# A change to a kernel

A Trainium2 kernel in raw Bass. Each change is traced through the code before it is run; then its result is given, and at the end why.

## The inputs

The reference program's inputs, by name, type and shape:

~~~text
x: float32 [2, 1024, 256]
ctx_1024: float32 [2, 64, 256]
g_xattn: float32 [1]
g_ffn: float32 [1]
L0_xattn_Wq: float32 [256, 16, 64]
L0_xattn_bq: float32 [16, 64]
L0_xattn_Wk: float32 [256, 16, 64]
L0_xattn_bk: float32 [16, 64]
L0_xattn_Wv: float32 [256, 16, 64]
L0_xattn_bv: float32 [16, 64]
L0_xattn_Wo: float32 [16, 64, 256]
L0_xattn_bo: float32 [256]
L0_ffn_W_gate_router: float32 [256, 8]
L0_ffn_expert_bias: float32 [8]
L0_ffn_Wg: float32 [8, 256, 192]
L0_ffn_Wu: float32 [8, 256, 192]
L0_ffn_Wd: float32 [8, 192, 256]
L0_ffn_Wg_s: float32 [256, 192]
L0_ffn_Wu_s: float32 [256, 192]
L0_ffn_Wd_s: float32 [192, 256]
~~~

## The kernel

This version passes the check below. Parts that the changes do not touch are left out, as marked.

~~~python
from contextlib import ExitStack
import concourse.bass as bass
from concourse import mybir
F32 = mybir.dt.float32
F32R = mybir.dt.float32r
I32 = mybir.dt.int32
U32 = mybir.dt.uint32
ALU = mybir.AluOpType
ACT = mybir.ActivationFunctionType
AX_X = mybir.AxisListType.X
P = 128
B, SEQ, D = 2, 1024, 256
# ... lines 13 to 17 left out
E, F = 8, 192
# ... lines 19 to 22 left out
T = TOKENS // P
TB = SEQ // P
TOPK = 2
SLOT_TILES = (TOKENS * TOPK + E * (P - 1)) // P
Q = SLOT_TILES + 1
RING = 4
TURNS = 2
# ... lines 30 to 37 left out
PLANE = 4
# ... lines 39 to 44 left out
def flamingo_layer(nc, x, ctx_kv, g_xattn, g_ffn, Wq, bq, Wk, bk, Wv, bv, Wo, bo,
                   W_router, expert_bias, Wg, Wu, Wd, Wg_s, Wu_s, Wd_s, out):
    stack = ExitStack()
    with stack:
        def sb(name, shape, dt=F32):
            return stack.enter_context(nc.sbuf_tensor(name, shape, dt))
# ... lines 51 to 57 left out
        plane = [AB_free[:, k, 1, :].rearrange("p (t d) -> p t d", d=D) for k in range(TOPK)]
# ... lines 59 to 99 left out
        xn2 = sb("xn2", [P, KEEP, ROW])
        xn2T_hi = [sb(f"xn2T_hi{q}", [P, KC, P], F32R) for q in range(2)]
        xn2T_lo = [sb(f"xn2T_lo{q}", [P, KC, P], F32R) for q in range(2)]
        tanh_g = sb("tanh_g", [P, F])
        gate_act = sb("gate_act", [P, F])
        hid = sb("hid", [P, 2 * P])
        late_hid = sb("late_hid", [P, T, F])
        hT_hi, hT_lo = pT_lo[:, 0:2, :], pT_lo[:, 2, :]
        iota_e = sb("iota_e", [P, E])
        iota_q = sb("iota_q", [P, Q])
        base_tiles = sb("base_tiles", [P, E])
        upper_f = late_hid[:, 0, 0:P]
        upper = sb("upper", [P, P], F32R)
        ones_r = sb("ones_r", [P, P], F32R)
        before = sb("before", [P, E, E])
        expert_b = sb("expert_b", [P, E])
        exp_neg = sb("exp_neg", [P, T, E])
        choice = sb("choice", [P, 4, E])
        top = sb("top", [P, 4, E])
        top_e = sb("top_e", [P, 4, E], U32)
        pair_row = sb("pair_row", [P, T])
        hot = sb("hot", [P, T, TOPK, E])
        hot_val = sb("hot_val", [P, T, TOPK, E])
        mask = sb("mask", [P, T, E], F32R)
        carry = sb("carry", [P, E], F32R)
        slot_i = sb("slot_i", [P, T, TOPK], I32)
        score = sb("score", [P, T, E])
        picked = sb("picked", [P, T, TOPK])
        weight = sb("weight", [P, T, TOPK])
        den = sb("den", [P, T])
        count_i = sb("count_i", [P, E], I32)
        start_prod = sb("start_prod", [P, E, E])
        start_f = sb("start_f", [P, E])
        gap = sb("gap", [P, E])
        tile_e = sb("tile_e", [P, Q])
        tile_gap = sb("tile_gap", [1, Q, E])
        tile_off = sb("tile_off", [1, Q])
# ... lines 137 to 143 stand in the diff
        sct_idx = [sb(f"sct_idx{k}", [P, 1], I32) for k in range(2 * RING)]
        y_sb = [probs[:, k * D:(k + 1) * D] for k in range(RING)]
        xg = [probs[:, RING * D + k * ROW:RING * D + (k + 1) * ROW] for k in range(RING - 1)]
        xg.append(pT_hi[:, :, :].rearrange("p c s -> p (c s)")[:, 0:ROW].bitcast(F32))
        fold = ExitStack()
        def fb(name, shape, dt=F32):
            return fold.enter_context(nc.sbuf_tensor(name, shape, dt))
        Wk_sb = fb("Wk_sb", [P, KC, H * DH])
        Wq_sb = fb("Wq_sb", [P, KC, H * DH])
        Wv_sb = fb("Wv_sb", [P, KC, H * DH])
        Wo_sb = fb("Wo_sb", [P, HP, D])
        WqT = fb("WqT", [P, HP, D])
        ctx_sb = fb("ctx_sb", [P, D])
        ctxT = fb("ctxT", [P, KC, P])
        bias_rows = fb("bias_rows", [3 * HP, P])
        bias_cols = fb("bias_cols", [P, 3 * HP])
        vT = fb("vT", [P, HP, B, P])
        raw_sh = fb("raw_sh", [P, KC, 2 * F + E])
        raw_ds = fb("raw_ds", [FH, 2, D])
        fold.close()
        W_hi = sb("W_hi", [P, E * KC, 2 * F], F32R)
        W_lo = sb("W_lo", [P, E * KC, 2 * F], F32R)
        raw_buf = [sb(f"raw_buf{q}", [P, 4 * D]) for q in range(2)]
        raw_w = [r[:, 0:KC * 2 * F].rearrange("p (k f) -> p k f", k=KC) for r in raw_buf]
        raw_d = [r[:, :].rearrange("p (e k d) -> p e k d", k=2, d=D) for r in raw_buf]
        Wd_hi, Wd_lo = [AB[:, 0, :, :].rearrange("p x (c d) -> p (x c) d", d=D) for AB in (AB_hi, AB_lo)]
        CHUNKS = T // 2
        bank = [stack.enter_context(nc.psum_tensor(f"bank{i}", [P, 512], F32)) for i in range(2, 8)]
        scores_ps = stack.enter_context(nc.psum_tensor("scores_ps", [P, HK], F32))
        pT_ps = bank[0:2]
        att_ps, xT_ps, h_ps, hy_ps = bank[2], bank[3], bank[4], bank[5]
        route = bank[5]
# ... lines 176 to 182 stand in the diff
        late_ps = [[att_ps, scores_ps[:, 0:512], scores_ps[:, 512:1024]][z % 3] if z < NB else sum_ps[z - NB] for z in range(T)]
        diag = [late_hid[:, n, 0:P] for n in range(2 * (T - NB))]
        gT_ps = [bank[3], bank[2]]
        eh_ps = [bank[4], scores_ps[:, 0:512]]
        ehT_ps = [bank[5], scores_ps[:, 512:1024]]
        ey_ps = [bank[0], bank[1]]
        rows_dram = nc.dram_tensor("rows_dram", [(PAD_TILE + 1) * P, ROW], F32, kind="Internal").ap()
        routed_dram = nc.dram_tensor("routed_dram", [TOPK * TOKENS, D], F32, kind="Internal").ap()
        ld_ctx = sem("ld_ctx")
        ld_k = [sem(f"ld_k{g}") for g in range(2)]
        ld_q = [sem(f"ld_q{g}") for g in range(2)]
        ld_x = [sem(f"ld_x{n}") for n in range(3)]
        ld_v = sem("ld_v")
        v_done = sem("v_done")
        ld_o = sem("ld_o")
        ld_misc = sem("ld_misc")
        zeroed = sem("zeroed")
        ld_sh = sem("ld_sh")
        ld_d = [sem("ld_d0"), sem("ld_d1")]
        pool_held = sem("pool_held")
        const_route = sem("const_route")
        route_step = sem("route_step")
        upper_done = sem("upper_done")
        mask_done = sem("mask_done")
        payload_done = sem("payload_done")
        rank_ps_done = sem("rank_ps_done")
        slot_done = sem("slot_done")
        carry_done = sem("carry_done")
        count_ps_done = sem("count_ps_done")
        pad_ready = sem("pad_ready")
        rows_put = [sem(f"rows_put{r}") for r in range(KEEP)]
        pads_put = sem("pads_put")
        filled = [sem(f"filled{s}") for s in range(REGION - FIRST + 1)]
        tile_row_done = sem("tile_row_done")
        tile_src_done = sem("tile_src_done")
        wd_hi_done = sem("wd_hi_done")
        wd_lo_done = sem("wd_lo_done")
# ... lines 220 to 234 left out
        plane0_loaded = [sem(f"plane0_loaded{c}") for c in range(T // PLANE)]
        plane1_loaded = [sem(f"plane1_loaded{c}") for c in range(T // PLANE)]
# ... lines 237 to 240 left out
        chunk_turns_done = sem("chunk_turns_done")
# ... lines 242 to 308 left out
        def token_loop(step, between=lambda t: None, first=1):
            for t in range(first, T):
                between(t)
                step(t, t % 2)
        def expert_loop(eng, step):
            turns = (SLOT_TILES - 5 - 2 * RING) // (TURNS * RING)
            for j in range(-4, 2 * RING):
                step(j, j % (TURNS * RING), None)
            with eng.Fori(0, turns) as i:
                for k in range(TURNS * RING):
                    step(TURNS * RING * (i + 1) + k, k, i)
            for j in range(TURNS * RING * (turns + 1), SLOT_TILES + 2):
# ... lines 321 to 327 left out
        def in_tiles(j):
            return not isinstance(j, int) or 0 <= j < SLOT_TILES
# ... lines 330 to 333 left out
        def after(eng, s, n):
            if not isinstance(n, int) or n > 0:
# ... lines 336 to 340 left out
        def load_plane(eng, k, t, n, loaded):
            rows = routed_dram[t * TOPK * P:(t + n) * TOPK * P, :].rearrange("(t p k) d -> p t k d", p=P, k=TOPK)
            eng.dma_start(plane[k][:, t:t + n, :], rows[:, :, k, :]).then_inc(loaded, 16)
        def fill_first(eng):
            eng.wait_ge(pad_ready, 3)
            eng.dma_start(rows_dram[PAD_TILE * P:(PAD_TILE + 1) * P, :], pad_rows[:, :]).then_inc(pads_put, 16)
            for e in range(E):
                area = rows_dram[e * REGION * P:(e * REGION + FIRST) * P, :]
                eng.dma_start(area.rearrange("(p r) d -> p r d", r=FIRST),
                              pad_rows[:, :].unsqueeze(1).to_broadcast([P, FIRST, ROW])).then_inc(filled[0], 16)
        def fill_next(eng, s):
            areas = rows_dram[0:PAD_TILE * P, :].rearrange("(e s p) d -> s p e d", s=REGION, p=P)
            eng.dma_start(areas[FIRST - 1 + s], pad_rows[:, :].unsqueeze(1).to_broadcast([P, E, ROW])).then_inc(filled[s], 16)
        block = stack.enter_context(nc.Block())
        @block.sync
        def _(sp):
# ... lines 357 to 361 left out
            for j, b_in in enumerate((bq, bk, bv)):
# ... lines 363 to 380 left out
            fill_first(sp)
            sp.wait_ge(B_done, HP)
            sp.wait_ge(wsh_done, 1)
            sp.wait_ge(wsh_hi_done, 2)
            for e in range(E):
                q = e % 2
                after(sp, w_lo_done, e - 1)
                for half, W in enumerate((Wg, Wu)):
                    sp.dma_start(raw_w[q][:, :, half * F:(half + 1) * F],
                                 W[e:e + 1, :, :].rearrange("o (k p) f -> p (o k) f", p=P)).then_inc(raw_loaded[q], 16)
            for n in range(4):
                if n < 2:
                    sp.wait_ge(w_lo_done, E - 1 + n)
                else:
                    sp.wait_ge(wd_lo_done, 2 * (n - 1))
                sp.dma_start(raw_d[n % 2][:, :, 0, :], Wd[2 * n:2 * n + 2, 0:FA, :].rearrange("e p d -> p e d")).then_inc(ld_d[n % 2], 16)
                for p in range(2):
                    sp.dma_start(raw_d[n % 2][p * FB:(p + 1) * FB, :, 1, :],
                                 Wd[2 * n:2 * n + 2, FA:F, :].rearrange("e p d -> p e d")).then_inc(ld_d[n % 2], 16)
                if n == 1:
                    for s in range(1, REGION - FIRST + 1):
                        fill_next(sp, s)
            src_regs = [sp.alloc_register(f"src{r}") for r in range(RING)]
            sources = []
            turns = []
            def turn_values(row):
                return [sp.value_load(row[:, r:r + 1], min_val=16, max_val=16 * (SLOT_TILES // RING + 1))
                        for r in range(RING)]
            sp.wait_ge(tile_src_done, 1)
            for r in range(KEEP):
                sp.wait_ge(rows_put[r], 16 * TOPK * T // KEEP)
            sp.wait_ge(pads_put, 16)
            def expert_step(j, k, i):
                n = j + RING
                if k % RING == 0 and in_tiles(n):
                    sp.load(src_regs, tile_src[0:1, bass.ds(n, RING)])
                    sources[:] = [sp.snap(r, min_val=0, max_val=PAD_TILE * P) for r in src_regs]
# ... lines 418 to 432 stand in the diff
                        sp.wait_ge(late_added, NB)
                    load_plane(sp, k, c * PLANE, PLANE, (plane1_loaded if k else plane0_loaded)[c])
            for c in range(4, NB // 2):
                sp.wait_ge(plane1_added, 2 * (c + 1))
                store(sp, c)
            for r in range(RING):
                sp.wait_ge(scattered[r], 16 * len(range(r, SLOT_TILES, RING)))
            sp.wait_ge(out_stored, 16 * (T // 2))
        @block.gpsimd
        def _(pool):
            nc.gpsimd.memset(ident[:, :], 0.0).then_inc(const_step, 1)
            nc.gpsimd.memset(minus_half[:, :], -0.5).then_inc(const_step, 1)
            nc.gpsimd.memset(eps_col[:, :], LN_EPS).then_inc(const_step, 1)
            nc.gpsimd.memset(minus_one[:, :], -1.0).then_inc(const_step, 1)
            nc.gpsimd.memset(half_row[:, :], 0.5).then_inc(const_half, 1)
            pool.wait_ge(const_step, 4)
            nc.gpsimd.affine_select(out=ident[:, :], in_=ident[:, :], compare_op=ALU.not_equal, fill=1.0,
                                    base=0, pattern=[[-1, P]], channel_multiplier=1).then_inc(const_step, 1)
            for c in range(2):
                nc.gpsimd.memset(prob[c][:, :], 0.0).then_inc(zeroed, 1)
            pool.wait_ge(const_step, 5)
            pool.wait_ge(zeroed, 2)
            nc.gpsimd.memset(vT[:, :, :, :], 0.0).then_inc(zeroed, 1)
            nc.gpsimd.iota(iota_e[:, :], [[1, E]], base=0, channel_multiplier=0,
                           allow_small_or_imprecise_dtypes=True).then_inc(const_route, 1)
            nc.gpsimd.iota(base_tiles[:, :], [[REGION, E]], base=0, channel_multiplier=0,
                           allow_small_or_imprecise_dtypes=True).then_inc(const_route, 1)
            nc.gpsimd.iota(iota_q[:, :], [[1, Q]], base=0, channel_multiplier=0,
                           allow_small_or_imprecise_dtypes=True).then_inc(const_route, 1)
            nc.gpsimd.memset(xn2[:, :, D:ROW], 0.0).then_inc(pad_ready, 1)
            nc.gpsimd.memset(pad_rows[:, :], 0.0).then_inc(pad_ready, 1)
            pool.wait_ge(pad_ready, 2)
            nc.gpsimd.iota(pair_row[:, :], [[TOPK * P, T]], base=0, channel_multiplier=TOPK,
                           allow_small_or_imprecise_dtypes=True).then_inc(const_route, 1)
            nc.gpsimd.memset(pad_rows[:, D + TOPK:D + TOPK + 1], FAR).then_inc(pad_ready, 1)
            nc.gpsimd.iota(before[:, :, :], [[-1, E], [1, E]], base=0, channel_multiplier=0,
# ... lines 469 to 472 left out
            nc.gpsimd.memset(ones_r[:, :].bitcast(F32), 1.0).then_inc(const_route, 1)
            nc.gpsimd.memset(upper_f, 1.0).then_inc(const_route, 1)
            pool.wait_ge(const_route, 9)
            nc.gpsimd.affine_select(out=upper_f, in_=upper_f, compare_op=ALU.is_gt, fill=0.0,
                                    base=0, pattern=[[1, P]], channel_multiplier=-1).then_inc(const_route, 1)
            def norm_factors(b):
                ts = slice(*NORMS[b])
                pool.wait_ge(mv1_done, NORMS[b][1])
                nc.gpsimd.tensor_scalar(ve1[:, ts], mv1[:, ts, 1], LN_EPS, None, ALU.add).then_inc(ln1_step, 1)
# ... lines 482 to 484 left out
                nc.gpsimd.tensor_tensor(shift1[:, ts], mv1[:, ts, 0], rstd1[:, ts], ALU.mult).then_inc(ln1_step, 1)
                pool.wait_ge(ln1_step, 4 * b + 3)
                nc.gpsimd.tensor_scalar(shift1[:, ts], shift1[:, ts], -1.0, 1.0, ALU.mult, ALU.add).then_inc(ln1_step, 1)
# ... lines 488 to 498 left out
            def hidden(v):
# ... lines 500 to 502 left out
                nc.gpsimd.tensor_tensor(gate_act[:, :], tanh_g[:, :], late_hid[:, v, :], ALU.mult).then_inc(gact_done, 1)
                pool.wait_ge(gact_done, v + 1)
                nc.gpsimd.tensor_tensor(late_hid[:, v, :], gate_act[:, :], late_hid[:, v + 1, :], ALU.mult).then_inc(hid_done, 1)
# ... lines 506 to 514 left out
            def put_tile(t, pair=range(TOPK)):
# ... lines 516 to 519 left out
            def second_norm(w):
                pool.wait_ge(mv2_done, w + 1)
                after(pool, xn2_done, w)
                nc.gpsimd.tensor_tensor(ve2[:, :], mv2[:, 1:2], eps_col[:, :], ALU.add).then_inc(ln2_step, 1)
                nc.gpsimd.tensor_tensor(neg_mean2[:, :], mv2[:, 0:1], minus_one[:, :], ALU.mult).then_inc(ln2_step, 1)
# ... lines 525 to 527 left out
                nc.gpsimd.tensor_tensor(shift2[:, :], neg_mean2[:, :], rstd2[:, :], ALU.mult).then_inc(ln2_step, 1)
            def step(t, q):
# ... lines 530 to 539 left out
                if inside(m):
                    pool.wait_ge(inv_done, m + 1)
                    pr = prob[1 - q][:, :].rearrange("p (h k) -> p h k", k=KV)
                    nc.gpsimd.tensor_tensor(pr, pr, row_inv[:, :].unsqueeze(2).to_broadcast([P, H, KV]),
                                            ALU.mult).then_inc(norm_done, 1)
# ... lines 545 to 565 left out
            token_loop(step, between, first=-3)
# ... lines 567 to 569 left out
            def late_add(z):
                pool.wait_ge(late_read, z + 1)
                nc.gpsimd.tensor_tensor(x_sb[:, z, :], late_out[:, z, :], x_sb[:, z, :], ALU.add).then_inc(late_added, 1)
            def expert_step(j, k, i):
                s = j - 2
                ks = (k - 2) % RING
                if in_tiles(s):
                    pool.wait_ge(ycopy_done, s + 1)
                    pool.sem_inc(pool_held, 1)
                    nc.gpsimd.indirect_dma_start(routed_dram[:, :], bass.IndirectOffsetOnAxis(ap=sct_idx[(k - 2) % (2 * RING)][:, 0:1], axis=0),
                                                 y_sb[ks][:, :], None, bounds_check=TOPK * TOKENS - 1,
                                                 oob_is_err=False).then_inc(scattered[ks], 16)
                if isinstance(j, int):
# ... lines 583 to 586 left out
        def _(act):
            def norm_x(n):
                for b, (a, _) in enumerate(NORMS):
# ... lines 590 to 624 left out
            def high_x(u):
                act.wait_ge(xT_done, u + 1)
                after(act, scores_done, u - 1)
                nc.scalar.activation(xnT_hi[u % 2][:, :, :], xT_ps[:, 0:D].rearrange("p (k s) -> p k s", k=KC),
# ... lines 629 to 661 left out
            def second_norm(w):
                act.wait_ge(ln2_step, 4 * w + 4)
                after(act, rows_put[w % KEEP], 16 * TOPK * (w // KEEP))
                nc.scalar.activation(xn2[:, w % KEEP, D + TOPK:D + TOPK + 1], pair_row[:, w:w + 1], ACT.Copy)
# ... lines 666 to 688 left out
            def high_xn2(w, q):
                act.wait_ge(x2T_done, w + 1)
                after(act, h_done, w - 1)
                nc.scalar.activation(xn2T_hi[q][:, :, :], xT_ps[:, 0:D].rearrange("p (k s) -> p k s", k=KC),
# ... lines 693 to 740 left out
            def expert_step(j, k, i):
# ... lines 742 to 748 left out
                if isinstance(j, int) and j == -1:
# ... lines 750 to 755 left out
                if isinstance(j, int) and j == SLOT_TILES:
                    late_hidden(NB)
                    late_hidden(NB + 1)
                if isinstance(j, int) and j == SLOT_TILES + 1:
# ... lines 760 to 769 left out
                n = j - (SLOT_TILES - 2 * (T - NB) + 1) if isinstance(j, int) else -1
# ... lines 771 to 787 left out
        def _(dve):
            dve.wait_ge(ctxT_ps, 1)
            nc.vector.tensor_copy(ctxT[:, :, :], bank[0][:, 0:KC * P].rearrange("p (k s) -> p k s", k=KC)).then_inc(ctxT_done, 1)
            nc.vector.tensor_scalar(bias_cols[:, 0:HP], bank[0][:, 256:256 + HP], DH ** -0.5 / D, None, ALU.mult).then_inc(ctxT_done, 1)
            nc.vector.tensor_copy(bias_cols[:, HP:3 * HP], bank[0][:, 256 + HP:256 + 3 * HP]).then_inc(ctxT_done, 1)
            dve.wait_ge(ctxT_done, 3)
            for j in range(HP // 2):
                dve.wait_ge(wqT_ps, j + 1)
                nc.vector.tensor_reduce(q_sum[:, 2 * j:2 * j + 2], bank[j][:, :].rearrange("p (c d) -> p c d", c=2),
                                        AX_X, ALU.add).then_inc(q_sum_done, 1)
                dve.wait_ge(q_sum_done, j + 1)
                nc.vector.scalar_tensor_tensor(out=q_beta[:, 2 * j:2 * j + 2], in0=q_sum[:, 2 * j:2 * j + 2],
                                               scalar=-DH ** -0.5 / D, in1=bias_cols[:, 2 * j:2 * j + 2],
                                               op0=ALU.mult, op1=ALU.add).then_inc(q_beta_done, 1)
            dve.wait_ge(zeroed, 2)
            for g in range(NG):
                dve.wait_ge(kv_ps, g + 1)
                for p in range(2):
                    rows = slice(64 * p, 64 * p + 64)
                    nc.vector.tensor_tensor(kT[g][rows, :, p, :], bank[4 + g][rows, :].rearrange("q (c s) -> q c s", c=GC),
                                            bias_cols[rows, HP + g * GC:HP + (g + 1) * GC].unsqueeze(2).to_broadcast([64, GC, P]),
                                            ALU.add).then_inc(kv_done, 1)
# ... lines 810 to 823 left out
            def finish_v(g):
# ... lines 825 to 827 left out
                for p in range(2):
                    rows = slice(64 * p, 64 * p + 64)
                    nc.vector.tensor_tensor(vT[rows, pairs, :, 64 * p:64 * p + 64],
                                            bank[4 + g][rows, :].rearrange("q (c b k) -> q c b k", b=B, k=KV),
                                            bias_cols[rows, 2 * HP + g * GC:2 * HP + (g + 1) * GC].unsqueeze(2).unsqueeze(3)
                                            .to_broadcast([64, GC, B, KV]), ALU.add).then_inc(kv_done, 1)
            def B_low(pairs):
                dve.wait_ge(gates_done, 2)
                for c in pairs:
                    dve.wait_ge(B_hi_done, c + 1)
                    nc.vector.scalar_tensor_tensor(out=B_lo[:, :, c, :],
                                                   in0=B_BANKS[c][:, :].rearrange("p (b d) -> p b d", b=B),
                                                   scalar=tgate[:, 0:1], in1=B_hi[:, :, c, :].bitcast(F32),
                                                   op0=ALU.mult, op1=ALU.subtract).then_inc(B_done, 1)
            dve.wait_ge(const_step, 5)
            steps = [0]
            def chain(ins):
                steps[0] += 1
                ins.then_inc(route_step, 1)
                dve.wait_ge(route_step, steps[0])
            def choose(b):
# ... lines 849 to 851 left out
                first = e_at[:, 0:g * TOPK].rearrange("p (t k) -> p t k", k=TOPK)
                dve.wait_ge(logit_done, z)
                chain(nc.vector.tensor_scalar(part, exp_neg[:, a:z, :], 1.0, None, ALU.add))
                chain(nc.vector.reciprocal(part, part))
                chain(nc.vector.tensor_tensor(choice[:, 0:g, :], part,
                                              expert_b[:, :].unsqueeze(1).to_broadcast([P, g, E]), ALU.add))
                for t in range(g):
                    largest = nc.vector.max(top[:, t, :], choice[:, t, :])
                chain(largest)
                for t in range(g):
                    index = nc.vector.max_index(top_e[:, t, :], top[:, t, :], choice[:, t, :])
                chain(index)
                nc.vector.tensor_tensor(first[:, :, 0], top_e[:, 0:g, 0], top_e[:, 0:g, 1], ALU.min)
                chain(nc.vector.tensor_tensor(first[:, :, 1], top_e[:, 0:g, 0], top_e[:, 0:g, 1], ALU.max))
                chain(nc.vector.tensor_tensor(hot[:, a:z, :, :], iota_e[:, :].unsqueeze(1).unsqueeze(1).to_broadcast([P, g, TOPK, E]),
                                              first.unsqueeze(3).to_broadcast([P, g, TOPK, E]), ALU.is_equal))
                r = a % KEEP
                n = min(g, KEEP - r)
                after(dve, rows_put[(z - 1) % KEEP], 16 * TOPK * ((z - 1) // KEEP))
                put = nc.vector.tensor_copy(xn2[:, r:r + n, D:D + TOPK], first[:, 0:n, :])
                if n < g:
                    put = nc.vector.tensor_copy(xn2[:, 0:g - n, D:D + TOPK], first[:, n:g, :])
                put.then_inc(payload_done, 1)
                with nc.allow_low_precision(reason="sums of zeros and ones"):
                    nc.vector.tensor_reduce(mask[:, a:z, :], hot[:, a:z, :, :].rearrange("p t k e -> p t e k"),
                                            AX_X, ALU.add).then_inc(mask_done, 1)
            def place(b, last=False):
                a, z = BATCHES[b]
                g = z - a
                rank = rank_at[:, 0:g * E].rearrange("p (t e) -> p t e", e=E)
                dve.wait_ge(rank_ps_done, b + 1)
                chain(nc.vector.tensor_tensor(hot_val[:, a:z, :, :], hot[:, a:z, :, :],
                                              rank.unsqueeze(2).to_broadcast([P, g, TOPK, E]), ALU.mult))
                with nc.allow_low_precision(reason="row numbers, whole and under 2 ** 15"):
                    nc.vector.tensor_reduce(slot_i[:, a:z, :], hot_val[:, a:z, :, :], AX_X, ALU.add).then_inc(slot_done, 1)
                if last:
                    return
                dve.wait_ge(mask_done, b + 1)
                chain(nc.vector.tensor_reduce(part_ps, mask[:, a:z, :].bitcast(F32).rearrange("p t e -> p e t"), AX_X, ALU.add))
                nc.vector.tensor_tensor(carry[:, :], part_ps, carry[:, :].bitcast(F32), ALU.add).then_inc(carry_done, 1)
                dve.wait_ge(carry_done, b + 2)
            def tables():
                chain(nc.vector.tensor_scalar(count_i[:, :], count_ps, float(P - 1), None, ALU.add))
                chain(nc.vector.tensor_scalar(count_i[:, :], count_i[:, :], P.bit_length() - 1, None, ALU.logical_shift_right))
                chain(nc.vector.tensor_copy(ctiles_ps, count_i[:, :]))
                chain(nc.vector.tensor_tensor(tiles_ps, ctiles_ps, base_tiles[:, :], ALU.subtract))
                chain(nc.vector.tensor_tensor(start_prod[:, :, :], before[:, :, :],
                                              tiles_ps.unsqueeze(1).to_broadcast([P, E, E]), ALU.mult))
                chain(nc.vector.tensor_reduce(start_f[:, :], start_prod[:, :, :], AX_X, ALU.add))
                chain(nc.vector.tensor_tensor(end_ps, tiles_ps, start_f[:, :], ALU.add))
                nc.vector.tensor_scalar(gap[:, :], tiles_ps, -1.0, float(REGION), ALU.mult, ALU.add)
                chain(nc.vector.tensor_tensor(cmp_ps, iota_q[:, :].unsqueeze(2).to_broadcast([P, Q, E]),
                                              end_ps.unsqueeze(1).to_broadcast([P, Q, E]), ALU.is_ge))
                chain(nc.vector.tensor_tensor(tile_gap[:, :, :], cmp_ps[0:1, :, :],
                                              gap[0:1, :].unsqueeze(1).to_broadcast([1, Q, E]), ALU.mult))
                chain(nc.vector.tensor_reduce(tile_off[:, :], tile_gap[:, :, :], AX_X, ALU.add))
# ... lines 908 to 920 stand in the diff
                nc.vector.scalar_tensor_tensor(out=gate_act[:, :], in0=tanh_g[:, :], scalar=1.0, in1=h_ps[:, 0:F],
                                               op0=ALU.add, op1=ALU.mult).then_inc(gact_done, 1)
                dve.wait_ge(gact_done, v + 1)
                nc.vector.tensor_tensor(late_hid[:, v, :], gate_act[:, :], h_ps[:, F:2 * F], ALU.mult).then_inc(hid_done, 1)
            def stacked_low(low, high, ps):
                nc.vector.tensor_tensor(low, ps[:, 0:P], high[:, 0, :].bitcast(F32), ALU.subtract)
                return nc.vector.tensor_tensor(high[FB:P, 1, :], ps[FB:P, P:2 * P], high[FB:P, 1, :].bitcast(F32), ALU.subtract)
            def low_xn2(w, q):
                dve.wait_ge(x2T_hi_done, w + 1)
                nc.vector.tensor_tensor(xn2T_lo[q][:, :, :], xT_ps[:, 0:D].rearrange("p (k s) -> p k s", k=KC),
                                        xn2T_hi[q][:, :, :].bitcast(F32), ALU.subtract).then_inc(x2T_lo_done, 1)
            def second_norm(t):
                dve.wait_ge(att_done, t + 1)
                dve.wait_ge(xn_done, t + 1)
                nc.vector.tensor_tensor(x_sb[:, t, :], att_ps[:, 0:D], x_sb[:, t, :], ALU.add).then_inc(x2_done, 1)
                dve.wait_ge(x2_done, t + 1)
                after(dve, mv2_done, t)
                nc.vector.bn_stats(stats2[:, :], x_sb[:, t, :]).then_inc(stats2_done, 1)
                dve.wait_ge(stats2_done, t + 1)
                after(dve, ln2_step, 4 * t)
                nc.vector.bn_aggr(mv2[:, :], stats2[:, :]).then_inc(mv2_done, 1)
            by_head = scores_ps[:, :].rearrange("p (h k) -> p h k", k=KV)
            def low_x(u):
                dve.wait_ge(xT_hi_done, u + 1)
                nc.vector.tensor_tensor(xnT_lo[u % 2][:, :, :], xT_ps[:, 0:D].rearrange("p (k s) -> p k s", k=KC),
                                        xnT_hi[u % 2][:, :, :].bitcast(F32), ALU.subtract).then_inc(xT_lo_done, 1)
            def low_p(t):
                for h in range(2):
                    dve.wait_ge(pT_hi_done, 2 * t + h + 1)
                    nc.vector.tensor_tensor(pT_lo[:, 4 * h:4 * h + 4, :], pT_ps[h][:, :].rearrange("p (c s) -> p c s", c=4),
                                            pT_hi[:, 4 * h:4 * h + 4, :].bitcast(F32), ALU.subtract).then_inc(pT_lo_done, 1)
            def sum_rows(m):
                dve.wait_ge(exp_done, m + 1)
                after(dve, inv_done, m)
                nc.vector.tensor_reduce(row_sum[:, :], prob[m % 2][:, :].rearrange("p (h k) -> p h k", k=KV),
                                        AX_X, ALU.add).then_inc(sum_done, 1)
                dve.wait_ge(sum_done, m + 1)
                after(dve, norm_done, m)
                nc.vector.reciprocal(row_inv[:, :], row_sum[:, :]).then_inc(inv_done, 1)
            def max_rows(u):
                dve.wait_ge(scores_done, u + 1)
                after(dve, sub_done, u)
                nc.vector.tensor_reduce(row_max[:, :], by_head, AX_X, ALU.max).then_inc(max_done, 1)
            def subtract(u):
                dve.wait_ge(max_done, u + 1)
                after(dve, pT_done, 2 * u - 2)
                nc.vector.tensor_tensor(prob[u % 2][:, :].rearrange("p (h k) -> p h k", k=KV), by_head,
                                        row_max[:, :].unsqueeze(2).to_broadcast([P, H, KV]),
                                        ALU.subtract).then_inc(sub_done, 1)
            def step(t, q):
# ... lines 971 to 973 left out
                for b, (_, z) in enumerate(BATCHES[:MOVED]):
# ... lines 975 to 993 left out
                for b, (_, z) in enumerate(BATCHES):
# ... lines 995 to 1004 left out
            chain(nc.vector.tensor_scalar(before[:, :, :], before[:, :, :], 0.0, None, ALU.is_lt))
# ... lines 1006 to 1020 left out
            B_low([2])
            subtract(1)
            B_low([3, 4])
            low_x(2)
            sum_rows(1)
            low_p(0)
            B_low([5, 6, 7])
            max_rows(2)
            subtract(2)
            second_norm(0)
            token_loop(step)
            place(4)
            choose(5)
            low_xn2(T - 1, (T - 1) % 2)
            hidden(T - 2)
            place(5)
            choose(6)
            dve.wait_ge(count_ps_done, 1)
            place(6, last=True)
            tables()
            hidden(T - 1)
            for n in (2, 3):
                part = slice(4 * n, 4 * n + 4)
                dve.wait_ge(wd_hi_done, n + 1)
                nc.vector.tensor_tensor(Wd_lo[:, part, :], raw_d[n % 2][:, :, :, :].rearrange("p e k d -> p (e k) d"),
                                        Wd_hi[:, part, :].bitcast(F32), ALU.subtract).then_inc(wd_lo_late, 1)
            def scores_again():
                chain(nc.vector.tensor_scalar(score[:, :, :], exp_neg[:, :, :], 1.0, None, ALU.add))
                chain(nc.vector.reciprocal(score[:, :, :], score[:, :, :]))
            def pick():
                chain(nc.vector.tensor_tensor(hot_val[:, :, :, :], hot[:, :, :, :],
                                              score[:, :, :].unsqueeze(2).to_broadcast([P, T, TOPK, E]), ALU.mult))
                chain(nc.vector.tensor_reduce(picked[:, :, :], hot_val[:, :, :, :], AX_X, ALU.add))
            def weigh():
                chain(nc.vector.tensor_tensor(den[:, :], picked[:, :, 0], picked[:, :, 1], ALU.add))
                chain(nc.vector.tensor_scalar(den[:, :], den[:, :], ROUTE_EPS, None, ALU.add))
                chain(nc.vector.reciprocal(den[:, :], den[:, :]))
# ... lines 1058 to 1068 stand in the diff
                                        ALU.logical_shift_left).then_inc(chunk_turns_done, 1)
            def add_low(c):
                dve.wait_ge(plane0_loaded[c], 16)
                for t in range(c * PLANE, (c + 1) * PLANE):
                    nc.vector.scalar_tensor_tensor(out=x_sb[:, t, :], in0=plane[0][:, t, :], scalar=weight[:, t, 0:1],
                                                   in1=x_sb[:, t, :], op0=ALU.mult, op1=ALU.add).then_inc(plane0_added, 1)
            def expert_step(j, k, i):
                n, d = j + 1, j - 1
                kn, kx = (k + 1) % RING, (k + 1) % 2
                ki = (k + 1) % (2 * RING)
                if isinstance(j, int) and j == 4:
                    scores_again()
                if isinstance(j, int) and j == 5:
# ... lines 1082 to 1089 stand in the diff
                                            xnT_hi[kx][:, :, :].bitcast(F32), ALU.subtract).then_inc(gT_lo_done, 1)
                if in_tiles(j):
                    dve.wait_ge(esilu_done, j + 1)
                    after(dve, ehT_done, j)
                    nc.vector.tensor_tensor(hid[:, 0:F], gate_act[:, :], eh_ps[k % 2][:, F:2 * F], ALU.mult)
                    nc.vector.tensor_tensor(hid[:, F:2 * P], gate_act[:, FA:F], eh_ps[k % 2][:, F + FA:2 * F], ALU.mult).then_inc(ehid_done, 1)
                if in_tiles(n):
                    after(dve, scattered[kn], 16 * ring_turn(j, k, i, 1 - RING))
                    nc.vector.scalar_tensor_tensor(out=sct_idx[ki][:, :], in0=xg[kn][:, D:D + 1], scalar=tile_e[:, bass.ds(n, 1)],
                                                   in1=xg[kn][:, D + TOPK:D + TOPK + 1], op0=ALU.not_equal,
                                                   op1=ALU.add).then_inc(sct_idx_done, 1)
                if isinstance(j, int) and j == SLOT_TILES:
                    dve.wait_ge(late_added, NB)
                    dve.wait_ge(weights_done, 1)
                    add_low(0)
                if in_tiles(d):
                    dve.wait_ge(ehT_hi_done, d + 1)
                    stacked_low(hT_lo, hT_hi, ehT_ps[kx]).then_inc(ehT_lo_done, 1)
            expert_loop(dve, expert_step)
            for c in range(NB // PLANE):
                if c:
                    add_low(c)
                dve.wait_ge(plane1_loaded[c], 16)
                for t in range(c * PLANE, (c + 1) * PLANE):
                    dve.wait_ge(plane0_added, t + 1)
                    nc.vector.scalar_tensor_tensor(out=x_sb[:, t, :], in0=plane[1][:, t, :], scalar=weight[:, t, 1:2],
                                                   in1=x_sb[:, t, :], op0=ALU.mult, op1=ALU.add).then_inc(plane1_added, 1)
        @block.tensor
        def _(pe):
            pe.wait_ge(const_step, 5)
            pe.wait_ge(ld_ctx, 16 * 4)
            for k in range(KC):
                nc.tensor.transpose(bank[0][:, k * P:(k + 1) * P], ctx_sb[:, k * P:(k + 1) * P], ident[:, :])
            nc.tensor.transpose(bank[0][:, 256:256 + 3 * HP], bias_rows[:, :], ident[0:3 * HP, 0:3 * HP]).then_inc(ctxT_ps, 1)
            pe.wait_ge(ctxT_done, 3)
            def project(W_sb, loaded):
                for g in range(NG):
# ... lines 1127 to 1176 left out
            def split_product(out_ap, a_hi, a_lo, b_hi, b_lo, first, last):
                nc.tensor.matmul(out_ap, a_hi, b_hi, start=first, stop=False)
# ... lines 1179 to 1214 left out
            def count(tiles, done):
                mm = nc.tensor.matmul(count_ps, ones_r[:, :], carry[:, :], start=True, stop=False)
                for t in tiles:
                    mm = nc.tensor.matmul(count_ps, ones_r[:, :], mask[:, t, :], start=False, stop=t == tiles[-1])
                mm.then_inc(done, 1)
            def rank(b):
# ... lines 1221 to 1224 left out
                nc.tensor.matmul(rank_at[:, 0:g * E], upper[:, :], mask[:, a:z, :].rearrange("p t e -> p (t e)"),
                                 start=True, stop=False, skip_group_check=True)
                for n in range(1, g):
                    nc.tensor.matmul(rank_at[:, n * E:g * E], ones_r[:, :], mask[:, a:z - n, :].rearrange("p t e -> p (t e)"),
                                     start=False, stop=False, skip_group_check=True)
                nc.tensor.matmul(rank_at[:, 0:g * E], ones_r[:, :], carry[:, :].unsqueeze(1).to_broadcast([P, g, E]),
                                 start=False, stop=True, skip_group_check=True).then_inc(rank_ps_done, 1)
            def transpose_xn2(w):
                pe.wait_ge(xn2_done, w + 1)
                pe.wait_ge(xT_lo_done, min(w + 4, T))
                for k in range(KC):
                    mm = nc.tensor.transpose(xT_ps[:, k * P:(k + 1) * P], xn2[:, w % KEEP, k * P:(k + 1) * P], ident[:, :])
# ... lines 1237 to 1249 left out
            def transpose_x(u):
# ... lines 1251 to 1253 left out
                for k in range(KC):
                    mm = nc.tensor.transpose(xT_ps[:, k * P:(k + 1) * P], xn[u % 2][:, k * P:(k + 1) * P], ident[:, :])
# ... lines 1256 to 1275 left out
            def step(t, q):
# ... lines 1277 to 1284 left out
                for b, (_, z) in enumerate(BATCHES):
                    if z + 2 == t and b != 3:
                        rank(b)
                if inside(w) and t < T - 2:
                    transpose_xn2(w)
                if inside(t):
                    attention(t)
                if t == T - 3:
                    rank(3)
                if t >= T - 2:
                    transpose_xn2(w)
            pe.wait_ge(A_done, 4)
            transpose_x(0)
            pe.wait_ge(A_done, 6)
            project(Wv_sb, [(ld_v, 16)] * NG)
            pe.wait_ge(A_done, KC * FOLD_JOBS)
            scores(0)
            transpose_x(1)
            fold_v([0, 1])
            scores(1)
            transpose_x(2)
            fold_v([2, 3, 4, 5])
            pe.wait_ge(B_done, 2)
            transpose_p(0)
            fold_v([6, 7])
            scores(2)
            attention(0)
            token_loop(step, between)
            rank(4)
            shared_up(T - 2, T % 2)
            pe.wait_ge(pT_lo_done, 2 * T)
            late_transpose(0)
            late_transpose(1)
            transpose_xn2(T - 1)
            pe.wait_ge(x2_done, T)
            late_down(0)
            rank(5)
            shared_up(T - 1, (T - 1) % 2)
            late_transpose(2)
            late_down(1)
# ... lines 1325 to 1331 stand in the diff
                late_down(z - 1)
            late_down(NB - 1)
            pe.wait_ge(tile_row_done, 1)
            pe.wait_ge(w_lo_done, E)
            pe.wait_ge(hid_done, T)
            row_regs = [[pe.alloc_register(f"row{q}_{r}") for r in range(RING)] for q in range(TURNS)]
            def expert_step(j, k, i):
                n, y, d = j + 1, j - 2, j - 1
                kn, kr = (k + 1) % RING, k % RING
                if in_tiles(y):
                    y_row = pe.snap(row_regs[(k - 2) // RING % TURNS][(k - 2) % RING], min_val=0, max_val=KC * (E - 1))
                if in_tiles(j):
                    h_row = pe.snap(row_regs[k // RING % TURNS][kr], min_val=0, max_val=KC * (E - 1))
                if isinstance(j, int) and 0 <= j <= 2:
                    pe.wait_ge(late_read, NB - 2 + j)
                if isinstance(j, int) and j == 1:
                    pe.wait_ge(wd_lo_done, 4)
                    pe.wait_ge(wd_lo_late, 2)
                if in_tiles(n):
                    after(pe, gathered[kn], 16 * (ring_turn(j, k, i, 1) + 1))
                    after(pe, gT_lo_done, n - 1)
                    for c in range(KC):
                        mm = nc.tensor.transpose(gT_ps[(k + 1) % 2][:, c * P:(c + 1) * P], xg[kn][:, c * P:(c + 1) * P], ident[:, :])
                    mm.then_inc(gT_done, 1)
                if in_tiles(j):
                    pe.wait_ge(gT_lo_done, j + 1)
                    after(pe, ehid_done, j - 1)
                    for c in range(KC):
                        mm = split_product(eh_ps[k % 2][:, 0:2 * F], xnT_hi[k % 2][:, c, :], xnT_lo[k % 2][:, c, :],
                                           W_hi[:, bass.ds(h_row + c, 1), :], W_lo[:, bass.ds(h_row + c, 1), :],
                                           c == 0, c == KC - 1)
                    mm.then_inc(eh_done, 1)
                if kr == RING - 1 and in_tiles(n):
                    q = (k + 1) // RING % TURNS
                    pe.load(row_regs[q], tile_row[0:1, bass.ds(n, RING)])
                if isinstance(j, int) and j == SLOT_TILES:
                    late_transpose(NB)
                    late_transpose(NB + 1)
                if isinstance(j, int) and j == SLOT_TILES + 1:
# ... lines 1371 to 1392 left out
            for z in range(NB, T):
                pe.wait_ge(plane0_loaded[z // PLANE], 16)
                tail_sum(z, diag[2 * (z - NB)], plane[0][:, z, :])
            for z in range(NB, T):
                pe.wait_ge(plane1_loaded[z // PLANE], 16)
# ... lines 1398 to 1401 left out
def kernel(**inputs):
# ... lines 1403 to 1408 left out
    for name in _INS:
        a = _np.ascontiguousarray(inputs[name])
        arrays[f"in_{name}_dram"] = a
        args.append(nc.dram_tensor(f"in_{name}_dram", a.shape, _mybir.dt.from_np(a.dtype), kind="ExternalInput").ap())
    args.append(nc.dram_tensor("out_dram", (B, SEQ, D), F32, kind="ExternalOutput").ap())
# ... lines 1414 to 1416 left out
~~~

## The check

Each version is built for the chip and then run in the instruction-level simulator with its race detector on. The run must end, and the outputs must be finite and agree with the reference within bounds. A version can fail by a data race, a semaphore race, a deadlock, NaN or inf, wrong values, a read of memory that it has not written, or a refusal by the build. The simulator fills memory that was never written with NaN and refuses most reads of bytes that still belong to an earlier tile.

## Change 1, to the kernel above

~~~diff
--- before.py
+++ after.py
@@ -137,7 +137,8 @@
         tile_src = sb("tile_src", [1, Q], I32)
         tile_row = sb("tile_row", [1, Q + RING], I32)
         ring_ahead = sb("ring_ahead", [1, RING])
-        chunk_count = sb("chunk_count", [1, TOPK, T // PLANE], I32)
+        chunk_sum, chunk_turn, chunk_has = [tile_gap[:, a:z, :] for a, z in ((0, 5), (8, 12), (16, 20))]
+        chunk_count = tile_gap[:, 24:28, :].bitcast(I32)
         chunk_slots = sb("chunk_slots", [1, TOPK, T // PLANE])
         chunk_turns = sb("chunk_turns", [1, TOPK, T // PLANE, RING], I32)
         pad_rows = sb("pad_rows", [P, ROW])
@@ -176,7 +177,7 @@
         rank_at, count_ps = route[:, 0:4 * E], route[:, 32:32 + E]
         score_at, e_at = route[:, 64:64 + 4 * E], route[:, 96:96 + 4 * TOPK]
         part_ps, ctiles_ps, tiles_ps, end_ps = [route[:, c:c + E] for c in (112, 120, 128, 136)]
-        last_ps = route[:, 480:480 + TOPK * T].rearrange("p (k t) -> p k t", t=T)
+        last_ps = xT_ps[:, 256:256 + T * E]
         cmp_ps = route[:, 160:160 + Q * E].rearrange("p (j e) -> p j e", e=E)
         lhT_ps = [pT_ps[z % 2] if z < NB else bank[2 + (z - NB) % 2] for z in range(T)]
         sum_ps = [bank[4], scores_ps[:, 0:512], scores_ps[:, 512:1024], bank[5]]
@@ -418,15 +419,14 @@
                 if in_tiles(n):
                     after(sp, sct_idx_done, j + 1)
                     sp.dma_start(xg[k % RING][:, :], rows_dram[bass.ds(sources[k % RING], P), :]).then_inc(gathered[k % RING], 16)
-                if isinstance(j, int) and 1 <= j < TOPK * T // PLANE:
-                    sp.wait_ge(chunk_turns_done, 1)
-                    turns.append(turn_values(chunk_turns[0:1, (j - 1) // PLANE, (j - 1) % PLANE, :]))
+                for k, first in enumerate((4, 32)):
+                    if isinstance(j, int) and first <= j < first + T // PLANE:
+                        sp.wait_ge(chunk_turns_done, 1)
+                        turns.append(turn_values(chunk_turns[0:1, k, j - first, :]))
             expert_loop(sp, expert_step)
             for k in range(TOPK):
                 for c in range(T // PLANE):
                     n = k * (T // PLANE) + c
-                    if n == 1:
-                        turns.append(turn_values(chunk_turns[0:1, TOPK - 1, T // PLANE - 1, :]))
                     for r in range(RING):
                         sp.wait_ge(scattered[r], turns[n][r])
                     if k:
@@ -908,13 +908,15 @@
                 chain(nc.vector.tensor_tensor(tile_off[:, :], tile_off[:, :], iota_q[0:1, :], ALU.add))
                 nc.vector.tensor_scalar(tile_src[:, :], tile_off[:, :], float(PAD_TILE), float(P), ALU.min,
                                         ALU.mult).then_inc(tile_src_done, 1)
+                nc.vector.memset(chunk_sum[:, 0, :], 0.0)
+                for c in range(T // PLANE):
+                    total = nc.vector.tensor_reduce(chunk_sum[:, c + 1, :],
+                                                    last_ps[0:1, 0:(c + 1) * PLANE * E].rearrange("o (t e) -> o e t", e=E), AX_X, ALU.add)
+                chain(total)
                 chain(nc.vector.tensor_reduce(tile_e[:, :], cmp_ps, AX_X, ALU.add))
                 chain(nc.vector.tensor_scalar(tile_e[:, :], tile_e[:, :], float(E - 1), None, ALU.min))
                 nc.vector.tensor_scalar(tile_row[:, 0:Q], tile_e[0:1, :], float(KC), None,
                                         ALU.mult).then_inc(tile_row_done, 1)
-                for c in range(T // PLANE):
-                    total = nc.vector.tensor_reduce(chunk_slots[:, :, c], last_ps[0:1, :, 0:(c + 1) * PLANE], AX_X, ALU.add)
-                chain(total)
             def hidden(v):
                 after(dve, hid_done, v)
                 dve.wait_ge(tanh_done, v + 1)
@@ -1058,11 +1060,15 @@
                 chain(nc.vector.tensor_scalar(den[:, :], den[:, :], tgate[:, 1:2], None, ALU.mult))
                 nc.vector.tensor_tensor(weight[:, :, :], picked[:, :, :], den[:, :].unsqueeze(2).to_broadcast([P, T, TOPK]),
                                         ALU.mult).then_inc(weights_done, 1)
-            def count_chunks():
-                chain(nc.vector.tensor_scalar(chunk_count[:, :, :], chunk_slots[:, :, :], float(P - 1), None, ALU.add))
-                chain(nc.vector.tensor_scalar(chunk_count[:, :, :], chunk_count[:, :, :], P.bit_length() - 1, None, ALU.logical_shift_right))
-                chain(nc.vector.tensor_tensor(chunk_slots[:, :, :], chunk_count[:, :, :],
-                                              start_f[0:1, E - TOPK:E].unsqueeze(2).to_broadcast([1, TOPK, T // PLANE]), ALU.add))
+            def last_turns():
+                chain(nc.vector.tensor_scalar(chunk_count, chunk_sum[:, 1:5, :], float(P - 1), None, ALU.add))
+                chain(nc.vector.tensor_scalar(chunk_count, chunk_count, P.bit_length() - 1, None, ALU.logical_shift_right))
+                nc.vector.tensor_tensor(chunk_has, chunk_sum[:, 1:5, :], chunk_sum[:, 0:4, :], ALU.is_gt)
+                chain(nc.vector.tensor_tensor(chunk_turn, chunk_count, start_f[0:1, :].unsqueeze(1).to_broadcast([1, T // PLANE, E]), ALU.add))
+            def count_turns():
+                chain(nc.vector.tensor_tensor(chunk_turn, chunk_turn, chunk_has, ALU.mult))
+                nc.vector.tensor_reduce(chunk_slots[:, 0, :], chunk_turn[:, :, 0:E - 1], AX_X, ALU.max)
+                chain(nc.vector.tensor_reduce(chunk_slots[:, 1, :], chunk_turn, AX_X, ALU.max))
                 chain(nc.vector.tensor_tensor(chunk_turns[:, :, :, :], chunk_slots[:, :, :].unsqueeze(3).to_broadcast([1, TOPK, T // PLANE, RING]),
                                               ring_ahead[:, :].unsqueeze(1).unsqueeze(1).to_broadcast([1, TOPK, T // PLANE, RING]), ALU.add))
                 nc.vector.tensor_scalar(chunk_turns[:, :, :, :], chunk_turns[:, :, :, :], RING.bit_length() - 1, 4, ALU.logical_shift_right,
@@ -1082,8 +1088,10 @@
                     pick()
                 if isinstance(j, int) and j == 6:
                     weigh()
-                if isinstance(j, int) and j == -2:
-                    count_chunks()
+                if isinstance(j, int) and j == 1:
+                    last_turns()
+                if isinstance(j, int) and j == 2:
+                    count_turns()
                 if in_tiles(n):
                     dve.wait_ge(gT_hi_done, n + 1)
                     nc.vector.tensor_tensor(xnT_lo[kx][:, :, :], gT_ps[kx][:, 0:D].rearrange("p (k s) -> p k s", k=KC),
@@ -1325,7 +1333,7 @@
             late_transpose(3)
             late_down(2)
             rank(6)
-            nc.tensor.matmul(last_ps, ones_r[:, :], mask[:, :, E - TOPK:E].rearrange("p t k -> p k t"), start=True, stop=True)
+            nc.tensor.matmul(last_ps, ones_r[:, :], mask[:, :, :].rearrange("p t e -> p (t e)"), start=True, stop=True)
             count(range(*BATCHES[6]), count_ps_done)
             for z in range(4, NB):
                 late_transpose(z)
~~~

### Trace

1. The hunks, in order.
 - SBUF: `chunk_sum`, `chunk_turn`, `chunk_has` and `chunk_count` become rows 0:5, 8:12, 16:20 and 24:28 of `tile_gap`.
 - PSUM: `last_ps` moves from `route` (`bank[5]`, columns 480 up) to `xT_ps` (`bank[3]`, columns 256 up).
 - SP: turn values load at j = 4..7 and j = 32..35; the load at `n == 1` goes.
 - DVE `tables()`: a memset and four reduces into `chunk_sum`, placed before `tile_row`; the old reduces go.
 - DVE: `count_chunks` becomes `last_turns` and `count_turns`, run at j = 1 and j = 2 instead of -2.
 - PE: the `last_ps` matmul covers all E experts.

2. Sizes. TOKENS is B*SEQ = 2048, so T = 16, T*E = 128 and `last_ps` is columns 256:384 of a 512-column bank. SLOT_TILES = (4096 + 1016)//128 = 39 and Q = 40, so `tile_gap` is [1, 40, 8]. The four row ranges are disjoint and end at 28. The I32 view of an F32 tile keeps 4 bytes. No space is added.

3. Does `tile_gap` still hold live data when `chunk_sum` overwrites it? Its reader is `chain(nc.vector.tensor_reduce(tile_off[:, :], tile_gap[:, :, :], AX_X, ALU.add))`, and `chain` waits for that increment. Another chained add follows before `memset(chunk_sum[:, 0, :], 0.0)`. The old readers are complete, and no later printed line uses the table as `tile_gap`.

4. Who writes each new row before its read? The memset gives row 0. For c = 0 the reduce takes columns 0:32 as [1, 8, 4] into row 1; for c = 3 it takes 0:128 as [1, 8, 16] into row 4. `chain(total)` is on the last of these in-order DVE instructions. `last_turns` then reads rows 1:5 and 0:4. All five rows are written.

5. Could the matmul hit `bank[3]` while ACT or DVE still reads `xT_ps[:, 0:D]`? The Trainium skill says PSUM collisions are per bank and quadrant, so disjoint columns do not help. The last readers are `high_xn2` and `low_xn2` for tile 15. PE issues `transpose_xn2(T - 1)`, then `shared_up(T - 1, ...)`, then `late_transpose(3)`, `late_down(2)`, `rank(6)`, then the new matmul. `shared_up`'s body is left out, but its operands are `xn2T_hi` and `xn2T_lo` of tile 15. The latter exists only after `low_xn2`, which itself follows ACT's `x2T_hi_done`. PE's program order then puts the matmul after both readers.

6. Does `start=True` break an accumulation in `bank[3]`? It clears the bits of the whole bank. The earlier contents are transposes already evacuated, so no sum is open there. The output is one group of 128 columns with `start` and `stop`; the moving operand is [P, 128]. Conversely, the rank and count groups in `bank[5]` no longer share with it.

7. What touches `bank[3]` after the matmul, before DVE's reads? `count(...)` writes `bank[5]` and increments `count_ps_done`; DVE waits on that before `tables()`, and PE matmuls complete in order, so the data is there. `late_transpose(z)` for z = 4..11 uses `pT_ps`, banks 0 and 1 (four `sum_ps` entries make NB 12). `late_down` uses `att_ps` (`bank[2]`) and `scores_ps`. The next writer is `gT_ps[0]`, `bank[3]`, at j = -1, after `pe.wait_ge(tile_row_done, 1)`. DVE increments that after `chain(total)`.

8. Do the numbers bound the right scatters? Rows in an expert are ranked in token order (`upper` strict, earlier tiles, carry). A token of chunk c with expert e sits in a slot tile below start[e] + ((cum[c+1][e] + 127) >> 7), where `chunk_count` supplies the second term. Slot tiles run expert by expert. `chunk_has` drops experts with no token in the chunk; the maximum covers every other one. Plane 0 holds the smaller index, at most 6, so 0:E-1 suffices; plane 1 takes all eight. The bound is safe for both.

9. Are the arithmetic steps ordered? `chunk_count`'s add and shift are chained; `chunk_has` is followed by the chained `chunk_turn`. In `count_turns` the product is chained, then two maxima ([1, 4, 7] and [1, 4, 8] to [1, 4]), the second chained. All run on partition 0, SBUF, Vector. `start_f` has no later printed writer.

10. Can a turn value leave the `min_val=16` bound? The expression yields 16*((slots + ahead) >> 2). The top is (39 + 3)//4 = 10, giving 160, the bound. A value below 16 needs fewer than four slot tiles before the last one used by a 512-token chunk. Expert 6 or a neighbour would normally be hit among 512 tokens, putting slots far above 4. It is data-dependent but remote.

11. SP trips. turns = (39 - 13)//8 = 3, so the static j are -4..7, the loop covers 8..31, and static j resume at 32..40. Thus j = 4..7 append indices 0..3 and j = 32..35 append 4..7, matching `n = k * (T // PLANE) + c`. Does the inner `for k` clobber the parameter? The gather uses `k % RING` before it, and nothing in the function follows it.

12. Can SP's wait at j = 4 hang? The gather just before it waits `sct_idx_done` 5, which DVE gives at j = 3, already after `count_turns` at j = 2. DVE's j ≤ 2 needs gathers issued earlier. No cycle.

13. Registers: eight sets of four are loaded as before. Across the loop 16 values live instead of 28. At j = 35 there are 32, but n = 39 is outside the tiles, so source registers are no longer used. The total number of loads is unchanged, and by these live counts no new pressure shows.

14. Plane loads may start earlier. Does a load overtake a scatter into its rows? Each ring semaphore has one scatter in flight, since `sct_idx` and y-buffer reuse wait on it, so 16*m means m landed. With step 8, every row read has landed.

15. Weighed: the riskiest new access is the matmul into `bank[3]`, closed before by `shared_up(T - 1)`'s operands and after by `chain(total)` ahead of `tile_row_done`. Residual doubt lies in the left-out wait in `shared_up` and the register bound. The forecast is a pass.

Verdict before the run: it passes the check (chance of passing: 86 in 100).

### Result

The version passed the check. It also gave the right result on a Trainium2 chip.

## Why change 1 passed

A near version failed with a data race:

~~~text
RaceCondition: Single-core race (core 0)
READ(tile_gap) without proper synchronization with prior op WRITE(tile_gap) which is DVE instruction #405, but this READ is only synchronized with DVE instructions through #404.
Prior Instruction I-3147 : DVE TensorTensor wait:S[route_step]>=80 out=[dt.float32@tile_gap_set+128:[[320, 1], [1, 32]]] in=[dt.float32@tile_gap_set+8:[[320, 1], [1, 32]], dt.float32@tile_gap_set:[[320, 1], [1, 32]]] op=AluOpType.is_gt 
Current Instruction I-3158 : DVE TensorTensor out=[dt.float32@tile_gap_set+64:[[320, 1], [1, 32]]] in=[dt.float32@tile_gap_set+64:[[320, 1], [1, 32]], dt.float32@tile_gap_set+128:[[320, 1], [1, 32]]] op=AluOpType.mult  update:S[route_step]++1
~~~

From that version to this one:

~~~diff
--- before.py
+++ after.py
@@ -1064,6 +1064,6 @@
                 chain(nc.vector.tensor_scalar(chunk_count, chunk_sum[:, 1:5, :], float(P - 1), None, ALU.add))
                 chain(nc.vector.tensor_scalar(chunk_count, chunk_count, P.bit_length() - 1, None, ALU.logical_shift_right))
+                nc.vector.tensor_tensor(chunk_has, chunk_sum[:, 1:5, :], chunk_sum[:, 0:4, :], ALU.is_gt)
                 chain(nc.vector.tensor_tensor(chunk_turn, chunk_count, start_f[0:1, :].unsqueeze(1).to_broadcast([1, T // PLANE, E]), ALU.add))
-                nc.vector.tensor_tensor(chunk_has, chunk_sum[:, 1:5, :], chunk_sum[:, 0:4, :], ALU.is_gt)
             def count_turns():
                 chain(nc.vector.tensor_tensor(chunk_turn, chunk_turn, chunk_has, ALU.mult))
~~~

The change could most easily have broken at `chunk_has`, whose write carries no increment of its own. In this version `nc.vector.tensor_tensor(chunk_has, ...)` stands before the chained add into `chunk_turn`. That add's `route_step` increment, and the DVE wait on it, therefore come after the `is_gt` on the same queue, so the multiply in `count_turns` is ordered behind both of its inputs.

In the near version the two lines are swapped: the `is_gt` follows the last chained instruction and nothing waits on it. The message names exactly this pair. I-3147 is the `is_gt` writing `tile_gap_set+128` (row 16 times 8 elements, `chunk_has`). I-3158 is the multiply reading `+64` (`chunk_turn`) and `+128`, ordered only through DVE #404, one short of #405.

The deciding rule, from the message and the code: a DVE read of what DVE wrote needs a semaphore wait that covers its producer, or an explicit drain between them, and without a drain a write without an increment of its own is covered only by the awaited increment of a later compute instruction on its queue, here a chained one. The Trainium skill agrees that DVE order alone does not make a read-after-write safe, but says one intervening DVE op removes the stale read. The j = 1 work lies between, so harm on a chip from the near version is unclear (not run).

The trace in hindsight. The forecast was right. Step 9 decided it: "`chunk_has` is followed by the chained `chunk_turn`" is the order that the near version lacks, though step 15 named the matmul into `bank[3]` as the riskiest access instead.



Steps 5 and 15 lean on the left-out body of `shared_up`. Step 10 leans on the unprinted `ring_ahead` values and calls the lower bound remote without proof. Step 14's "one scatter in flight" rests on left-out lines: `sct_idx` has eight buffers, so its reuse alone does not force it.

For the inputs run, the pass settles the `bank[3]` ordering, the value bounds and the register count.

To carry over. When a DVE chain is regrouped into functions run at different steps, check that every write without an increment of its own is followed, before the first read, by a chained instruction or another compute instruction whose increment is awaited, or by an explicit drain, the last line of each function above all.
